# A change to a kernel

A Trainium2 kernel in Tile. Each change is traced through the code before it is run; then its result is given, and at the end why.

## The inputs

From the reference program:

~~~python
kernel_name = 'mk_recurrent_d1_jaxref_r4_d0d26a'
~~~

The reference program's inputs, by name, type and shape:

~~~text
L0_attn_x: float32 [16, 512, 256]
L0_attn_v_w: float32 [256, 256]
L0_attn_v_b: float32 [256]
L0_attn_out_w: float32 [256, 256]
L0_attn_out_b: float32 [256]
L0_attn_qmod_w: float32 [256, 16]
L0_attn_qmod_b: float32 [16]
L0_attn_kmod_w: float32 [256, 16]
L0_attn_kmod_b: float32 [16]
L0_attn_gate_w: float32 [256, 256]
L0_attn_gate_b: float32 [256]
L0_attn_mod_w: float32 [256, 128]
L0_attn_mod_b: float32 [128]
L0_attn_mod_basis: float32 [8, 16, 16]
L0_attn_freqs: float32 [16, 16, 8, 2]
L0_attn_amps: float32 [16, 16, 8]
L0_attn_phases: float32 [16, 16, 8]
L0_attn_cq_w: float32 [256, 128]
L0_attn_ck_w: float32 [256, 128]
L0_attn_ffn_w1: float32 [256, 1024]
L0_attn_ffn_b1: float32 [1024]
L0_attn_ffn_w2: float32 [1024, 256]
L0_attn_ffn_b2: float32 [256]
L0_attn_ln1_g: float32 [256]
L0_attn_ln1_b: float32 [256]
L0_attn_ln2_g: float32 [256]
L0_attn_ln2_b: float32 [256]
L0_ffn_w_gate: float32 [704, 256]
L0_ffn_w_up: float32 [704, 256]
L0_ffn_w_down: float32 [256, 704]
~~~

## The kernel

This version passes the check below.

~~~python
import math
from contextlib import ExitStack
import numpy as np
import concourse.bass as bass
import concourse.tile as tile
from concourse import mybir
from concourse.masks import make_identity
from concourse._compat import with_exitstack
F32 = mybir.dt.float32
I32 = mybir.dt.int32
F32R = mybir.dt.float32r
AF = mybir.ActivationFunctionType
ALU = mybir.AluOpType
AX = mybir.AxisListType
PSUM = bass.MemoryType.PSUM
DRAM = bass.MemoryType.DRAM
B, S, D = 16, 512, 256
H, M, W, R = 16, 16, 8, 8
HD = D // H
I_FF = 704
D_FF = 4 * D
ALPHA, MIX, STEP_A = 3.0, 0.15, 6.0
P = 128
NT = S // P
NC = D // P
CR = 8
SLOT = 32
VS = HD + 1
KS = 4 * CR + 4
KM = KS + 2
RV = 640
NEG = -1.0e30
LN_EPS = 1e-5
ROUND = 12582912.0
TURN = 6.283185
LEVEL = 6291456.0
EXPONENT = 0x7F800000
UNDER = 1.0 + 2.0**-22
@with_exitstack
def tile_block(ctx: ExitStack, tc: tile.TileContext, a: dict, pos: bass.AP, win: bass.AP, out: bass.AP):
    nc = tc.nc
    in_order = mybir.DependencyInfo(mybir.DependencyClass.NoSync, mybir.DependencyReason.DATA)
    class InOrder:
        def __init__(self, engine, fixed):
            self.engine, self.fixed, self.last = engine, fixed, None
        def follow(self, i):
            if self.fixed:
                if self.last is not None:
                    tc.add_manual_dep(i.ins, self.last.name, in_order, reason="order of an engine")
                self.last = i.ins
            return i
        def __getattr__(self, name):
            op = getattr(self.engine, name)
            return lambda *args, **kw: self.follow(op(*args, **kw))
    pe, dve = InOrder(nc.tensor, True), InOrder(nc.vector, False)
    def row_to_partitions(pool, src, n, name, eng=None):
        t = pool.tile([P, n], F32, name=name, tag=name)
        (eng or nc.sync).dma_start(out=t, in_=src.partition_broadcast(P))
        return t
    keep = ctx.enter_context(tc.tile_pool(name="keep", bufs=1))
    dram = ctx.enter_context(tc.tile_pool(name="scratch", bufs=1, space=DRAM))
    rstd = [keep.tile([P, NT], F32, name=f"rs{b}", tag=f"rs{b}") for b in range(B)]
    nmr = [keep.tile([P, NT], F32, name=f"nmr{b}", tag=f"nmr{b}") for b in range(B)]
    ident = keep.tile([P, P], F32, name="ident", tag="ident")
    make_identity(nc, ident)
    mhalf = keep.tile([P, NT], F32, name="mhalf", tag="mhalf")
    nc.gpsimd.memset(mhalf, -0.5)
    rv = dram.tile([B, H, RV], F32, name="rv", tag="rv")
    sb = ctx.enter_context(tc.tile_pool(name="sb", bufs=1))
    ps_m = ctx.enter_context(tc.tile_pool(name="ps_m", bufs=1, space=PSUM))
    ps_s = ctx.enter_context(tc.tile_pool(name="ps_s", bufs=1, space=PSUM))
    ps_c = ctx.enter_context(tc.tile_pool(name="ps_c", bufs=1, space=PSUM))
    ps = ctx.enter_context(tc.tile_pool(name="ps", bufs=3, space=PSUM))
    def load_x(b, t=None):
        if t is None:
            t = sb.tile([P, NT, D + 2], F32, name=f"x_{b}", tag="x", bufs=2)
        nc.sync.dma_start(out=t[:, :, :D], in_=a["x"][b].rearrange("(t p) d -> p t d", p=P))
        return t
    def statistics(mv, src):
        st = sb.tile([P, nc.vector.BN_STATS_DIM], F32, name="st", tag="st", bufs=2)
        dve.bn_stats(st, src)
        dve.bn_aggr(mv, st)
    def inverse_deviation(rs, var):
        nc.gpsimd.tensor_scalar(rs, var, LN_EPS, None, ALU.add)
        nc.gpsimd.tensor_tensor(rs, rs, mhalf[:, : rs.shape[1]], ALU.pow)
    def statistics_of(b, x):
        for t in range(NT):
            statistics(x[:, t, D : D + 2], x[:, t, :D])
        inverse_deviation(rstd[b], x[:, :, D + 1])
        nc.gpsimd.tensor_scalar(nmr[b], x[:, :, D], -1.0, None, ALU.mult)
        nc.gpsimd.tensor_tensor(nmr[b], nmr[b], rstd[b], ALU.mult)
    def layernorm(src, mean, rs, gain, bias):
        dve.scalar_tensor_tensor(src, src, mean, gain, ALU.subtract, ALU.mult)
        dve.scalar_tensor_tensor(src, src, rs, bias, ALU.mult, ALU.add)
    x_first = load_x(0)
    FR = 2 * 32 + H
    pos_sb = sb.tile([FR, S], F32, name="pos_sb", tag="ct0")
    fr = sb.tile([FR, M * W], F32, name="fr", tag="xqT")
    fr2 = sb.tile([H, M * W, 2], F32, name="fr2", tag="sl", bufs=2)
    dve.memset(pos_sb, 0.0)
    dve.memset(fr, 0.0)
    nc.sync.dma_start(out=fr2, in_=a["freqs"].rearrange("h m w c -> h (m w) c"))
    nc.sync.dma_start(out=fr[64:FR, :], in_=a["phases"].rearrange("h m w -> h (m w)"))
    for c in range(3):
        nc.sync.dma_start(out=pos_sb[32 * c : 32 * c + H, :], in_=pos[c].partition_broadcast(H))
    wq = keep.tile([P, NC, P], F32, name="wq", tag="wq")
    wk = keep.tile([P, NC, P], F32, name="wk", tag="wk")
    wm = keep.tile([P, NC, 64], F32, name="wm", tag="wm")
    m_bias = keep.tile([64, 1], F32, name="m_bias", tag="m_bias")
    wv = keep.tile([P, NC, D], F32, name="wv", tag="wv")
    wo = keep.tile([P, NC, D], F32, name="wo", tag="wo")
    nc.gpsimd.memset(wm, 0.0)
    nc.gpsimd.memset(m_bias, 0.0)
    for w, name in ((wq, "cq_w"), (wk, "ck_w")):
        nc.scalar.dma_start(out=w, in_=a[name].rearrange("(c p) n -> p c n", p=P))
    for at, name in ((0, "qmod"), (32, "kmod")):
        nc.scalar.dma_start(out=wm[:, :, at : at + H], in_=a[name + "_w"].rearrange("(c p) n -> p c n", p=P))
        nc.scalar.dma_start(out=m_bias[at : at + H, :], in_=a[name + "_b"].rearrange("(h o) -> h o", o=1))
    nc.scalar.dma_start(out=wv, in_=a["v_w"].rearrange("(c p) n -> p c n", p=P))
    NF = D_FF // P
    w1 = keep.tile([P, NC, D_FF], F32, name="w1", tag="w1")
    w2 = keep.tile([P, NF, D], F32, name="w2", tag="w2")
    fb1 = keep.tile([P, NF], F32, name="fb1", tag="fb1")
    sums = keep.tile([P, P], F32R, name="sums", tag="sums")
    rows = keep.tile([P, 3, D], F32R, name="rows", tag="rows")
    NI = (I_FF + P - 1) // P
    i_rows = [min(P, I_FF - i * P) for i in range(NI)]
    wgT = keep.tile([P, NC, I_FF], F32, name="wgT", tag="wgT")
    wuT = keep.tile([P, NC, I_FF], F32, name="wuT", tag="wuT")
    wdT = keep.tile([P, NI, D], F32, name="wdT", tag="wdT")
    v_aug = [keep.tile([P, NT, H, VS], F32, name=f"va{i}", tag=f"va{i}") for i in range(2)]
    def fp4_stages(dst, src, n, width):
        nb = width // 16
        widest = 2 * D if width <= 2 * D else I_FF
        def temporary(name, columns):
            return sb.tile([P, widest // columns], F32, name=f"{name}{widest}", tag=f"{name}{widest}")[
                :n, : width // columns
            ]
        amax, scale, inv = (temporary(x, 16) for x in ("amax", "scale", "inv"))
        def blocks(t):
            return t.rearrange("p (n k) -> p n k", k=16)
        def per_block(t):
            return t.unsqueeze(2).to_broadcast([n, nb, 16])
        dve.tensor_reduce(amax, blocks(src), AX.X, ALU.max, apply_absolute_value=True)
        dve.tensor_scalar(inv, amax, UNDER / 6.0, UNDER * 1e-12, ALU.mult, ALU.max)
        dve.reciprocal(inv, inv)
        nc.gpsimd.tensor_tensor(blocks(dst), blocks(src), per_block(inv), ALU.mult)
        nc.gpsimd.tensor_scalar(scale, amax, 1.0 / 6.0, 1e-12, ALU.mult, ALU.max)
        yield
        m = sb.tile([P, I_FF], F32, name="m", tag="m")[:n, :width]
        dve.tensor_scalar(m.bitcast(I32), dst.bitcast(I32), EXPONENT, None, ALU.bitwise_and)
        dve.tensor_scalar(m, m, 1.0, LEVEL, ALU.max, ALU.mult)
        yield
        dve.tensor_tensor(dst, dst, m, ALU.add)
        yield
        dve.tensor_tensor(dst, dst, m, ALU.subtract)
        nc.gpsimd.tensor_tensor(blocks(dst), blocks(dst), per_block(scale), ALU.mult)
    def fp4(dst, src, n, width):
        for _ in fp4_stages(dst, src, n, width):
            pass
    def bank(name):
        return ps.tile([P, 512], F32, name=name, tag="mm")
    mm = pe.matmul
    def turn(dst, src, one=ident):
        pe.transpose(dst, src, one)
    mask = sb.tile([P, S], F32, name="mask", tag="mask")
    nc.gpsimd.memset(mask, 0.0)
    nc.gpsimd.affine_select(
        out=mask[:, S - P :], in_=mask[:, S - P :], pattern=[[-1, P]], compare_op=ALU.is_ge, fill=NEG,
        base=P - 1, channel_multiplier=-1,
    )
    q_d = [dram.tile([H, KS, S], F32, name=f"q_d{i}", tag=f"q_d{i}") for i in range(2)]
    k_d = [dram.tile([H, KM, S], F32, name=f"k_d{i}", tag=f"k_d{i}") for i in range(2)]
    units = sb.tile([2 * H, S], F32, name="units", tag="junk")
    dve.memset(units, 1.0)
    own = 4 * CR
    for i in range(2):
        for image, at in ((q_d[i], own + 2), (k_d[i], own), (k_d[i], own + 4)):
            nc.sync.dma_start(out=image[:, at : at + 2, :], in_=units)
    cp = ps_c.tile([P, S], F32, name="cp", tag="cp")
    dve.memset(cp, 0.0)
    xns, vas, gates = {}, {}, {}
    later = []
    def caught_up():
        while later:
            later.pop(0)()
    SHARED = (((0, 0),), ((1, 0), (3, 384)), ((2, 0),))
    def biased(acc, i, lhs, rhs):
        mm(acc, sums, rows[:, i, :], start=True, stop=False)
        for c in range(len(lhs)):
            mm(acc, lhs[c], rhs[c], start=False, stop=(c == len(lhs) - 1))
    def project(b, x):
        xn = sb.tile([P, NT, D], F32, name=f"xn_{b}", tag="xn", bufs=3)
        xns[b] = xn
        for t in range(NT):
            nc.scalar.activation(
                xn[:, t, :], x[:, t, :D], AF.Identity, bias=nmr[b][:, t : t + 1], scale=rstd[b][:, t : t + 1]
            )
        xnT = sb.tile([P, NC, S], F32, name=f"xnT_{b}", tag="xnT")
        for c in range(NC):
            tp = bank(f"xtp_{b}_{c}")
            for t in range(NT):
                turn(tp[:, t * P : (t + 1) * P], xn[:, t, c * P : (c + 1) * P])
            if b == 0:
                nc.scalar.activation(xnT[:, c, :], tp, AF.Copy, accum_out=pooled_first[:, c : c + 1])
            else:
                nc.scalar.copy(xnT[:, c, :], tp)
            yield 0.43
        def halves(name, tag):
            return tuple(
                sb.tile([P, S], F32R, name=f"{name}_{half}_{b}", tag=t, bufs=n)
                for half, t, n in (("hi", "hi", 2), ("lo", tag, 1))
            )
        def split(acc, hi, lo, flip, scale, bias, places):
            step = slice(None, None, -1) if flip else slice(None)
            if bias is None:
                nc.scalar.activation(hi[:, step], acc, AF.Copy, scale=scale)
                op, by = ALU.mult, scale
            else:
                nc.scalar.activation(hi[:, step], acc, AF.Identity, bias=bias)
                op, by = ALU.add, bias
            def rest():
                dve.scalar_tensor_tensor(lo[:, step], acc, by, hi[:, step].bitcast(F32), op, ALU.subtract)
                for half, to in zip((hi, lo), places):
                    for place in to:
                        nc.sync.dma_start(out=place, in_=half.bitcast(F32))
            later.append(rest)
        def projected(w, n):
            acc = bank(f"qk_{b}_{w.name}")
            for c in range(NC):
                mm(acc[:n], w[:, c, :], xnT[:, c, :], start=(c == 0), stop=(c == NC - 1))
            return acc
        qi, ki = q_d[b % 2], k_d[b % 2]
        def content(image, *which):
            return [image[:, CR * i : CR * (i + 1), :] for i in which]
        acc = projected(wq, P)
        split(acc, *halves("q", "hT" if b > 1 else "lo"), True, MIX / math.sqrt(8.0), None, (content(qi, 0, 1), content(qi, 2, 3)))
        yield 1.71
        acc = projected(wk, P)
        split(acc, *halves("k", "lo"), False, 1.0, None, (content(ki, 0, 2), content(ki, 1, 3)))
        yield 1.71
        acc = projected(wm, 64)
        hi, lo = halves("m", "lo")
        for p0, image, at, flip in ((0, qi, own, True), (32, ki, own + 2, False)):
            part = slice(p0, p0 + H)
            split(acc[part], hi[part], lo[part], flip, 1.0, m_bias[part, :], [[image[:, at + i, :]] for i in range(2)])
        yield 1.71
        va = v_aug[b % 2]
        vas[b] = va
        for t in range(NT):
            vp = bank(f"vp_{b}_{t}")
            biased(
                vp[:, :D], 0, [xnT[:, c, t * P : (t + 1) * P] for c in range(NC)], [wv[:, c, :] for c in range(NC)]
            )
            nc.scalar.copy(va[:, t, :, 0:HD], vp[:, :D].rearrange("p (h d) -> p h d", d=HD))
            yield 0.96
    def operands(b, g):
        qs, ks = [], []
        for pair in range(2):
            qT = sb.tile([P, S], F32R, name=f"qT_{b}_{g}_{pair}", tag="qT", bufs=4)
            kT = sb.tile([P, S], F32R, name=f"kT_{b}_{g}_{pair}", tag="kT", bufs=4)
            for i in range(2):
                h = 4 * g + 2 * pair + i
                nc.sync.dma_start(out=qT[64 * i : 64 * i + KS, :].bitcast(F32), in_=q_d[b % 2][h])
                nc.sync.dma_start(out=kT[64 * i : 64 * i + KM, :].bitcast(F32), in_=k_d[b % 2][h])
            qs.append(qT)
            ks.append(kT)
        mx = sb.tile([P, 4, NT], F32, name=f"mx_{b}_{g}", tag="mx", bufs=2)
        return qs, ks, mx
    def maxima(b, g, ops, step, pair):
        qs, ks, mx = ops
        acc = ps_m.tile([P, 2, S], F32, name=f"ms_{b}_{g}_{pair}_{step}", tag="ms")
        for t, at in SHARED[step]:
            n = S - t * P
            for i in range(2):
                p0 = 64 * i
                mm(
                    acc[:, i, at : at + n],
                    qs[pair][p0 : p0 + KS, t * P : (t + 1) * P],
                    ks[pair][p0 : p0 + KS, :n],
                    start=True,
                    stop=True,
                    skip_group_check=True,
                )
        for t, at in SHARED[step]:
            n = S - t * P
            for i in range(2):
                junk = sb.tile([P, S], F32, name=f"junk_{b}_{g}_{pair}_{i}_{t}", tag="junk")
                dve.tensor_tensor_reduce(
                    junk[:, :n], acc[:, i, at : at + n], mask[:, S - n :], 1.0, -3.0e38, ALU.add, ALU.max,
                    mx[:, 2 * pair + i, t : t + 1],
                )
    def subtracted(b, g, ops):
        qs, ks, mx = ops
        n = 4 * NT
        mp = bank(f"mp_{b}_{g}")
        turn(mp[:n, :P], mx.rearrange("p h t -> p (h t)"))
        hi = sb.tile([n, P], F32R, name=f"mhi_{b}_{g}", tag="mhi")
        lo = sb.tile([n, P], F32R, name=f"mlo_{b}_{g}", tag="mlo")
        nc.scalar.activation(hi, mp[:n, :P], AF.Copy, scale=-1.0)
        dve.scalar_tensor_tensor(lo, mp[:n, :P], -1.0, hi.bitcast(F32), ALU.mult, ALU.subtract)
        for pair in range(2):
            for i, half in enumerate((hi, lo)):
                nc.sync.dma_start(
                    out=qs[pair][KS + i :: 64, :].bitcast(F32).rearrange("h (t p) -> h t p", p=P),
                    in_=half[2 * pair * NT : 2 * (pair + 1) * NT, :].bitcast(F32),
                )
    def table_of(b, g):
        table = sb.tile([P, 4, S], F32, name=f"table_{b}_{g}", tag="table", bufs=2)
        line = rv[b, 4 * g, :]
        nc.sync.dma_start(out=table, in_=bass.AP(line.tensor, line.offset, [[1, P], [RV, 4], [1, S]]))
        return table
    def weights(b, g, ops, table, where, step, pair):
        qs, ks, mx = ops
        width = sum(S - j * P for j, at in SHARED[step])
        if pair == 0:
            pr = sb.tile([P, 4, width], F32, name=f"pr_{b}_{g}_{step}", tag=f"pr{step}", bufs=2 if step == 0 else 1)
            for j, at in SHARED[step]:
                where[j] = pr[:, :, at : at + S - j * P]
            where[NT + step] = pr
        pr = where[NT + step]
        acc = ps_s.tile([P, 2, S], F32, name=f"ws_{b}_{g}_{pair}_{step}", tag="ws")
        for j, at in SHARED[step]:
            n = S - j * P
            for i in range(2):
                p0 = 64 * i
                mm(
                    acc[:, i, at : at + n],
                    ks[pair][p0 : p0 + KM, j * P : (j + 1) * P],
                    qs[pair][p0 : p0 + KM, :n],
                    start=True,
                    stop=True,
                    skip_group_check=True,
                )
        nc.scalar.activation(pr[:, 2 * pair : 2 * pair + 2, :], acc[:, :, :width], AF.Exp)
        mine = slice(2 * pair, 2 * pair + 2)
        for j, at in SHARED[step]:
            part = where[j][:, mine, :]
            nc.gpsimd.tensor_tensor(part, part, table[:, mine, j * P :], ALU.mult)
    def context(b, g, where):
        for j in range(NT):
            n = S - j * P
            for i in range(4):
                mm(
                    cp[SLOT * i : SLOT * i + VS, :n],
                    vas[b][:, j, 4 * g + i, :],
                    where[j][:, i, :],
                    start=(j == 0),
                    stop=(j == NT - 1),
                    skip_group_check=True,
                )
        ct = sb.tile([P, S], F32, name=f"ct_{b}_{g}", tag=f"ct{g}")
        nc.scalar.copy(ct[:, ::-1], cp)
        return ct
    def output(b, h, cts, half, mv):
        cTs = {}
        def normal(t):
            tp = bank(f"ctp_{b}_{t}").rearrange("p (h s) -> p h s", s=SLOT)
            for g in range(H // 4):
                turn(tp[:, 4 * g : 4 * g + 4, :].rearrange("p h s -> p (h s)"), cts[g][:, t * P : (t + 1) * P])
            rinv = sb.tile([P, H], F32, name=f"rinv_{b}_{t}", tag="rinv", bufs=2)
            dve.reciprocal(rinv, tp[:, :, HD])
            cx = sb.tile([P, H, HD], F32, name=f"cx_{b}_{t}", tag="cx", bufs=3)
            dve.tensor_tensor(cx, tp[:, :, 0:HD], rinv.unsqueeze(2).to_broadcast([P, H, HD]), ALU.mult)
            return cx.rearrange("p h d -> p (h d)")
        def turned(t, cx):
            t2 = bank(f"ct2_{b}_{t}")
            for c in range(NC):
                turn(t2[:, c * P : (c + 1) * P], cx[:, c * P : (c + 1) * P])
            cTs[t] = sb.tile([P, D], F32, name=f"cT_{b}_{t}", tag="cx", bufs=3)
            nc.scalar.copy(cTs[t], t2[:, :D])
        def product(t):
            op = bank(f"op_{b}_{t}")
            cT = cTs[t]
            biased(op[:, :D], 1, [cT[:, c * P : (c + 1) * P] for c in range(NC)], [wo[:, c, :] for c in range(NC)])
            later.append(lambda: add(t, op))
        def add(t, op):
            dve.tensor_tensor(h[:, t, :], op[:, :D], h[:, t, :], ALU.add)
            statistics(mv[:, t, :], h[:, t, :])
        first, second = 2 * half, 2 * half + 1
        cx = normal(first)
        yield 0.43
        cx2 = normal(second)
        yield 0.43
        turned(first, cx)
        yield 0.21
        turned(second, cx2)
        yield 0.21
        product(first)
        yield 0.96
        product(second)
        yield 0.96
    def normalised(b, h, half, mv):
        rs = sb.tile([P, 2], F32, name=f"rs1_{b}_{half}", tag="rs1")
        inverse_deviation(rs, mv[:, 2 * half : 2 * half + 2, 1])
        for i in range(2):
            t = 2 * half + i
            layernorm(h[:, t, :], mv[:, t, 0:1], rs[:, i : i + 1], g1, b1)
            yield
    def turned_h(b, h, half):
        hT = sb.tile([P, NC, 2 * P], F32, name=f"hT_{b}_{half}", tag="hT")
        tp = bank(f"htp_{b}_{half}")
        for c in range(NC):
            for t in range(2):
                turn(tp[:, (2 * c + t) * P : (2 * c + t + 1) * P], h[:, 2 * half + t, c * P : (c + 1) * P])
        nc.scalar.copy(hT.rearrange("p c t -> p (c t)"), tp)
        return hT
    def expand(b, half, hT):
        acts = []
        for f in range(NF):
            fp = bank(f"f1_{b}_{half}_{f}")
            for c in range(NC):
                mm(fp[:, : 2 * P], w1[:, c, f * P : (f + 1) * P], hT[:, c, :], start=(c == 0), stop=(c == NC - 1))
            act = sb.tile([P, 2 * P], F32, name=f"act_{b}_{half}_{f}", tag="act", bufs=NF + 2)
            nc.scalar.activation(act, fp[:, : 2 * P], AF.Gelu, bias=fb1[:, f : f + 1])
            acts.append(act)
        return acts
    def contract(b, h, half, acts, mv):
        def add(t, f2):
            dve.tensor_tensor(h[:, t, :], f2[:, :D], h[:, t, :], ALU.add)
            statistics(mv[:, t, :], h[:, t, :])
        for t in range(2 * half, 2 * half + 2):
            f2 = bank(f"f2_{b}_{t}")
            at = (t % 2) * P
            mm(f2[:, :D], sums, rows[:, 2, :], start=True, stop=False)
            for f in range(NF):
                mm(f2[:, :D], acts[f][:, at : at + P], w2[:, f, :], start=False, stop=(f == NF - 1))
                if f % 2:
                    yield 0.88
            later.append(lambda t=t, f2=f2: add(t, f2))
    def finish(b, h, half, mv, gated):
        rs = sb.tile([P, 2], F32, name=f"rs2_{b}_{half}", tag="rs2")
        inverse_deviation(rs, mv[:, 2 * half : 2 * half + 2, 1])
        for i in range(2):
            t = 2 * half + i
            layernorm(h[:, t, :], mv[:, t, 0:1], rs[:, i : i + 1], g2, b2)
            xr = sb.tile([P, D], F32, name=f"xr_{b}_{t}", tag="xr", bufs=1)
            nc.sync.dma_start(out=xr, in_=a["x"][b, t * P : (t + 1) * P, :])
            gt = gated[:, t, :]
            nc.gpsimd.tensor_tensor(gt, gt, h[:, t, :], ALU.mult)
            nc.gpsimd.tensor_tensor(gt, gt, xr, ALU.add)
            nc.sync.dma_start(out=out[b, t * P : (t + 1) * P, :], in_=gt)
            yield
    HI = I_FF // 2
    def quantised(b, t, count):
        xq = sb.tile([P, 2, D], F32, name=f"xq_{b}_{t}", tag="xq", bufs=2)
        src = xns[b][:, t : t + count, :].rearrange("p t d -> p (t d)")
        return xq, fp4_stages(xq.rearrange("p t d -> p (t d)")[:, : count * D], src, P, count * D)
    def turned_x(b, t, xq):
        xq = xq[:, t % 2, :]
        tp = bank(f"xqtp_{b}_{t}")
        for c in range(NC):
            turn(tp[:, c * P : (c + 1) * P], xq[:, c * P : (c + 1) * P])
        xqT = sb.tile([P, D], F32, name=f"xqT_{b}_{t}", tag="xqT")
        nc.scalar.copy(xqT, tp[:, :D])
        return xqT
    def hidden(b, t, xqT):
        hid = sb.tile([P, I_FF], F32, name=f"hid_{b}_{t}", tag="hid", bufs=2)
        def halves():
            for s in range(2):
                cut = slice(s * HI, (s + 1) * HI)
                if s == 1:
                    both = ps_s.tile([P, 2, S], F32, name=f"gu_{b}_{t}", tag="ws")
                    gp, up = both[:, 0, :], both[:, 1, :]
                else:
                    gp, up = bank(f"gp_{b}_{t}"), bank(f"up_{b}_{t}")
                for wT, acc in ((wgT, gp), (wuT, up)):
                    for c in range(NC):
                        mm(
                            acc[:, :HI],
                            xqT[:, c * P : (c + 1) * P],
                            wT[:, c, cut],
                            start=(c == 0),
                            stop=(c == NC - 1),
                        )
                sl = sb.tile([P, HI], F32, name=f"sl_{b}_{t}_{s}", tag="sl", bufs=2)
                nc.scalar.activation(sl, gp[:, :HI], AF.Silu)
                dve.tensor_tensor(hid[:, cut], up[:, :HI], sl, ALU.mult)
                yield
        return hid, halves(), fp4_stages(hid, hid, P, I_FF)
    def turned_hidden(b, t, hq):
        hqT = sb.tile([P, NI, P], F32, name=f"hqT_{b}_{t}", tag="hqT")
        for first, count in ((0, 4), (4, 2)):
            tp = bank(f"hqtp_{b}_{t}_{first}")
            for i in range(count):
                n = i_rows[first + i]
                turn(tp[:n, i * P : (i + 1) * P], hq[:, (first + i) * P : (first + i) * P + n])
            full = sum(i_rows[first + i] == P for i in range(count))
            nc.scalar.copy(hqT[:, first : first + full, :].rearrange("p i t -> p (i t)"), tp[:, : full * P])
            if full < count:
                n = i_rows[first + full]
                nc.scalar.copy(hqT[:n, first + full, :], tp[:n, full * P : (full + 1) * P])
        return hqT
    def gate(b, t, hqT):
        dp = bank(f"dp_{b}_{t}")
        for i in range(NI):
            n = i_rows[i]
            mm(dp[:, :D], hqT[:n, i, :], wdT[:n, i, :], start=(i == 0), stop=(i == NI - 1))
        nc.scalar.activation(gates[b][:, t, :], dp[:, :D], AF.Silu)
    class Work:
        def __init__(self, pieces):
            self.pieces, self.left = pieces, 0.0
        def spend(self, budget):
            self.left += budget
            while self.left > 0.0:
                cost = next(self.pieces, None)
                if cost is None:
                    break
                self.left -= cost
    def take(pieces, count):
        for _ in range(count):
            yield next(pieces)
    amps_rows = sb.tile([H, M * W], F32, name="amps_rows", tag="mhi")
    nc.scalar.dma_start(out=amps_rows, in_=a["amps"].rearrange("h m w -> h (m w)"))
    def early(n, name):
        return sb.tile([P, D], F32, name=name, tag="act", bufs=NF + 2)[:n]
    gw = [early(P, f"gw{c}") for c in range(NC)]
    mw = early(P, "mw").rearrange("p (c n) -> p c n", c=NC)
    gb = early(B, "gb")
    mb = sb.tile([P, 1], F32, name="mb", tag="mb")
    basis = sb.tile([P, M], F32, name="basis", tag="basis")
    window = sb.tile([P, S], F32, name="window", tag="hT")
    zeros = sb.tile([P, 2, RV - S], F32, name="zeros", tag="mlo")
    for c in range(NC):
        nc.scalar.dma_start(out=gw[c], in_=a["gate_w"][c * P : (c + 1) * P, :])
    nc.scalar.dma_start(out=mw, in_=a["mod_w"].rearrange("(c p) n -> p c n", p=P))
    plain = sb.tile([1, 3, D], F32, name="plain", tag="pr1")
    low = sb.tile([1, 3, D], F32R, name="low", tag="hqT")
    for i, name in enumerate(("v_b", "out_b", "ffn_b2")):
        nc.scalar.dma_start(out=plain[:, i, :], in_=a[name].rearrange("(o n) -> o n", o=1))
    dve.memset(rows.bitcast(F32), 0.0)
    dve.memset(sums.bitcast(F32), 1.0)
    statistics_of(0, x_first)
    nc.scalar.copy(rows[0:1], plain)
    dve.tensor_tensor(low, plain, rows[0:1].bitcast(F32), ALU.subtract)
    nc.sync.dma_start(out=rows[1:2].bitcast(F32), in_=low.bitcast(F32))
    for t in v_aug:
        nc.gpsimd.memset(t, 1.0)
    pooled_first = sb.tile([P, NC], F32, name="pooled_first", tag="pooled_first")
    x_second = load_x(1)
    def raw_weights(name, parts):
        t = sb.tile([P, I_FF], F32, name=name, tag="hid", bufs=2)
        for to, cut, src in parts:
            nc.sync.dma_start(out=t[to, cut], in_=src)
        return t
    every = slice(0, P)
    def gate_and_up_weights():
        last, half = 5 * P, I_FF - 5 * P
        both = ((a["w_gate"], wgT), (a["w_up"], wuT))
        turning = None
        for i in range(6):
            if i < 4:
                (src, wT), first = both[i % 2], i // 2 * 2
                parts = [(every, slice(k * D, (k + 1) * D), src[(first + k) * P : (first + k + 1) * P, :]) for k in range(2)]
                places = [(wT[:, :, first * P : (first + 2) * P], 0, 2 * P)]
            elif i == 4:
                parts = [(every, slice(k * D, (k + 1) * D), both[k][0][last - P : last, :]) for k in range(2)]
                places = [(both[k][1][:, :, last - P : last], k * P, P) for k in range(2)]
            else:
                parts = [(slice(k * half, (k + 1) * half), slice(0, D), both[k][0][last:, :]) for k in range(2)]
                places = [(both[k][1][:, :, last:], k * half, half) for k in range(2)]
            width = D if i == 5 else 2 * D
            raw = raw_weights(f"raw_{i}", parts)
            fp4(raw[:, :width], raw[:, :width], P, width)
            if turning is not None:
                turn_weights(*turning)
            turning = (i, raw, width, places)
            yield 0.43
        turn_weights(*turning)
        yield 0.2
    def turn_weights(i, raw, width, places):
        tp = bank(f"wtp_{i}")
        rows_ = width // NC
        for k in range(width // D):
            for c in range(NC):
                turn(tp[:, c * rows_ + k * P : c * rows_ + (k + 1) * P], raw[:, k * D + c * P : k * D + (c + 1) * P])
        for to, at, n in places:
            nc.scalar.copy(to, tp[:, :width].rearrange("p (c n) -> p c n", c=NC)[:, :, at : at + n])
    gate_and_up = gate_and_up_weights()
    next(gate_and_up)
    beginning = project(0, x_first)
    for _ in take(beginning, 5):
        caught_up()
    ops = operands(0, 0)
    def banded(name, free, pattern, base, width):
        t = sb.tile([P] + free, F32, name=name, tag=name)
        nc.gpsimd.memset(t, 1.0)
        nc.gpsimd.affine_select(
            out=t, in_=t, pattern=pattern, compare_op=ALU.is_ge, fill=0.0, base=base, channel_multiplier=1
        )
        nc.gpsimd.affine_select(
            out=t, in_=t, pattern=[[-k, n] for k, n in pattern], compare_op=ALU.is_ge, fill=0.0,
            base=width - 1 - base, channel_multiplier=-1,
        )
        return t
    of_head = banded("of_head", [H // 2], [[-M, H // 2]], 0, M)
    of_mod = banded("of_mod", [H], [[-R, H]], 0, R)
    of_gate = banded("of_gate", [2, 2 * M], [[M * W, 2], [-W, 2 * M]], 0, W)
    nc.gpsimd.dma_start(out=gb, in_=a["gate_b"].partition_broadcast(B))
    nc.gpsimd.dma_start(out=mb, in_=a["mod_b"].rearrange("(p o) -> p o", o=1))
    for r in range(R):
        nc.gpsimd.dma_start(out=basis[r::R, :], in_=a["mod_basis"][r])
    nc.gpsimd.dma_start(out=window, in_=win.partition_broadcast(P))
    nc.gpsimd.memset(zeros, 0.0)
    nc.gpsimd.dma_start(
        out=rv.rearrange("b h u -> (b h) u").rearrange("(p n) u -> p n u", n=2)[:, :, S:RV], in_=zeros
    )
    own_rows = sb.tile([FR, H], F32, name="own_rows", tag="mdT")
    dve.memset(own_rows, 0.0)
    for c in range(3):
        at = slice(32 * c, 32 * c + H)
        nc.scalar.copy(own_rows[at, :], ident[at, at])
        if c < 2:
            nc.scalar.copy(fr[at, :], fr2[:, :, c])
    nc.scalar.activation(pos_sb, pos_sb, AF.Copy, scale=1.0 / (2.0 * math.pi))
    frs = sb.tile([FR, H, M * W], F32, name="frs", tag="pr0", bufs=2)
    dve.tensor_tensor(
        frs, fr.unsqueeze(1).to_broadcast([FR, H, M * W]), own_rows.unsqueeze(2).to_broadcast([FR, H, M * W]), ALU.mult
    )
    ap = bank("amps_ps")
    turn(ap[:, :H], amps_rows, ident[:H, :H])
    amp = sb.tile([P, H, 2 * M], F32, name="amp", tag="junk")
    dve.tensor_tensor(
        amp.rearrange("p (k e) q -> p k e q", e=2),
        ap[:, :H].rearrange("p (k e) -> p k e", e=2).unsqueeze(3).to_broadcast([P, H // 2, 2, 2 * M]),
        of_gate.unsqueeze(1).to_broadcast([P, H // 2, 2, 2 * M]),
        ALU.mult,
    )
    mod = early(P, "mod").rearrange("p (h m) -> p h m", m=M)
    dve.tensor_tensor(
        mod, basis.unsqueeze(1).to_broadcast([P, H, M]), of_mod.unsqueeze(2).to_broadcast([P, H, M]), ALU.mult
    )
    def gate_tables(first, n, pT):
        md = bank(f"md_{first}")
        for c in range(NC):
            mm(md[:, :n], mw[:, c, :], pT[:, c, :], start=(c == 0), stop=(c == NC - 1))
        yield 0.5
        mdT = sb.tile([P, B], F32, name=f"mdT_{first}", tag="mdT")
        dve.tensor_scalar(mdT[:, :n], md[:, :n], mb, None, ALU.add)
        gp = bank(f"gl_{first}")
        for c in range(NC):
            mm(gp[:n, : H * M], pT[:, c, :], gw[c], start=(c == 0), stop=False)
        mm(gp[:n, : H * M], mdT[:, :n], mod.rearrange("p h m -> p (h m)"), start=False, stop=True)
        flat = early(n, f"gl_{first}")
        gl = flat.rearrange("b (h m) -> b h m", m=M)
        dve.tensor_tensor(flat, gp[:n, : H * M], gb[:n], ALU.add)
        mx = sb.tile([B, H], F32, name=f"gmx_{first}", tag="gmx")[:n]
        dve.tensor_reduce(mx, gl, AX.X, ALU.max)
        dve.tensor_tensor(gl, gl, mx.unsqueeze(2).to_broadcast([n, H, M]), ALU.subtract)
        nc.scalar.activation(gl, gl, AF.Exp)
        sm = sb.tile([B, H], F32, name=f"gsm_{first}", tag="gsm")[:n]
        dve.tensor_reduce(sm, gl, AX.X, ALU.add)
        dve.reciprocal(sm, sm)
        dve.tensor_tensor(gl, gl, sm.unsqueeze(2).to_broadcast([n, H, M]), ALU.mult)
        yield 0.6
        gT = bank(f"gT_{first}")
        for c in range(2):
            turn(gT[:, c * B : c * B + n], flat[:, c * P : (c + 1) * P], ident[:n, :n])
        yield 0.2
        own = early(P, f"own_{first}").rearrange("p (c n) -> p c n", c=2)
        dens = sb.tile([P, 2, S], F32, name=f"dens_{first}", tag="table", bufs=2)
        rows_ = H // 2 * n
        for c in range(2):
            mine = own[:, c, :rows_]
            dve.tensor_tensor(
                mine.rearrange("p (h b) -> p h b", b=n),
                gT[:, c * B : c * B + n].unsqueeze(1).to_broadcast([P, H // 2, n]),
                of_head.unsqueeze(2).to_broadcast([P, H // 2, n]),
                ALU.mult,
            )
            kn = bank(f"kern_{first}_{c}")
            mm(kn[:rows_], mine, kernels[:, c, :], start=True, stop=True)
            nc.scalar.activation(dens[:rows_, c, :], kn[:rows_], AF.Sigmoid, scale=STEP_A)
            dve.scalar_tensor_tensor(
                dens[:rows_, c, :], dens[:rows_, c, :], ALPHA, window[:rows_], ALU.mult, ALU.mult
            )
        nc.scalar.activation(dens[:rows_], dens[:rows_], AF.Exp)
        for c in range(2):
            nc.sync.dma_start(
                out=rv[first : first + n, c * H // 2 : (c + 1) * H // 2, 0:S].rearrange("b h u -> h b u"),
                in_=dens[:rows_, c, :],
            )
    pT_first = sb.tile([P, NC, 1], F32, name="pT_first", tag="pT_first")
    dve.tensor_scalar(pT_first[:, :, 0], pooled_first, 1.0 / S, None, ALU.mult)
    kernels = sb.tile([P, 2, S], F32, name="kernels", tag="gated", bufs=2)
    tables = gate_tables(0, 1, pT_first)
    next(gate_and_up)
    kps = [bank(f"kernels_ps{c}") for c in range(2)]
    rests = {}
    for k in range(H // 2 + 1):
        if k < H // 2:
            pool, tag = ((ps_m, "ms"), (ps_s, "ws"))[k % 2]
            arg = pool.tile([P, 2, S], F32, name=f"arg{k}", tag=tag)
            for e in range(2):
                mm(arg[:, e, :], frs[:, 2 * k + e, :], pos_sb, start=True, stop=True)
            rests[k] = sb.tile([P, 2, S], F32, name=f"rest{k}", tag="table", bufs=2)
            dve.tensor_scalar(rests[k], arg, ROUND, None, ALU.add)
            dve.scalar_tensor_tensor(rests[k], rests[k], -ROUND, arg, ALU.add, ALU.subtract)
        if k in (1, 3, 5):
            next(tables)
        if k in (2, 4, 6, 8):
            next(gate_and_up)
        if k > 0:
            k -= 1
            tag, bufs = (("pr1", 1), ("gated", 2))[k % 2]
            sines = sb.tile([P, 2, S], F32, name=f"sines{k}", tag=tag, bufs=bufs)
            nc.scalar.activation(sines, rests[k], AF.Sin, scale=-TURN)
            acc, row = kps[k // 4], 2 * M * (k % 4)
            for e in range(2):
                mm(
                    acc[row : row + 2 * M, :], amp[:, 2 * k + e, :], sines[:, e, :],
                    start=(e == 0), stop=(e == 1), skip_group_check=True,
                )
            if k % 4 == 3:
                nc.scalar.copy(kernels[:, k // 4, :], acc)
    for _ in tables:
        pass
    for i in range(6):
        maxima(0, 0, ops, i // 2, i % 2)
        next(beginning, None)
    subtracted(0, 0, ops)
    xq, stages = quantised(0, 0, 2)
    for _ in stages:
        pass
    def down_weights():
        for c in range(NC):
            raw = raw_weights(f"raw_d{c}", [(every, slice(0, I_FF), a["w_down"][c * P : (c + 1) * P, :])])
            for _ in fp4_stages(raw, raw, P, I_FF):
                yield 0.3
            yield 0.3
            for first, count in ((0, 4), (4, 2)):
                tp = bank(f"wtp_d{c}_{first}")
                for i in range(count):
                    n = i_rows[first + i]
                    turn(tp[:n, i * P : (i + 1) * P], raw[:, (first + i) * P : (first + i) * P + n])
                full = sum(i_rows[first + i] == P for i in range(count))
                cols = slice(c * P, (c + 1) * P)
                nc.scalar.copy(
                    wdT[:, first : first + full, cols], tp[:, : full * P].rearrange("p (i n) -> p i n", n=P)
                )
                if full < count:
                    n = i_rows[first + full]
                    nc.scalar.copy(wdT[:n, first + full, cols], tp[:n, full * P : (full + 1) * P])
            yield 1.3
    nc.scalar.dma_start(out=fb1, in_=a["ffn_b1"].rearrange("(c p) -> p c", p=P))
    g1 = row_to_partitions(keep, a["ln1_g"], D, "g1")
    b1 = row_to_partitions(keep, a["ln1_b"], D, "b1")
    g2 = row_to_partitions(keep, a["ln2_g"], D, "g2")
    b2 = row_to_partitions(keep, a["ln2_b"], D, "b2")
    nc.sync.dma_start(out=wo, in_=a["out_w"].rearrange("(c p) n -> p c n", p=P))
    pooled = early(B - 1, "pooled")
    seconds, spread = {}, {}
    def read(b):
        statistics_of(b, seconds[b])
        spread[b] = sb.tile([P, NT, B - 1], F32, name=f"spread_{b}", tag="spread", bufs=6)
        nc.gpsimd.memset(spread[b], 0.0)
        nc.gpsimd.tensor_copy(spread[b][:, :, b - 1], rstd[b])
    def pool_of(b):
        acc = bank(f"pooled_{b}")[: B - 1]
        for t in range(NT):
            mm(acc[:, : D + 1], spread[b][:, t, :], seconds[b][:, t, : D + 1], start=(t == 0), stop=(t == NT - 1))
        shift = sb.tile([B, 1], F32, name=f"shift_{b}", tag="shift")[: B - 1]
        nc.scalar.copy(shift, acc[:, D : D + 1])
        if b == 1:
            dve.tensor_scalar(pooled, acc[:, :D], shift, None, ALU.subtract)
        else:
            dve.scalar_tensor_tensor(pooled, acc[:, :D], shift, pooled, ALU.subtract, ALU.add)
    def load_ahead(b):
        place = None
        if b % 4 > 1:
            place = (w1, w2)[b % 2].rearrange("p c n -> p (c n)")[:, : NT * (D + 2)]
            place = place.rearrange("p (t d) -> p t d", t=NT)
        seconds[b] = load_x(b, place)
    def means(first, last):
        for b in range(first, last + 1):
            if b + 2 < B:
                read(b + 2)
            pool_of(b)
            if b + 4 < B:
                load_ahead(b + 4)
            yield 1.8
    def gates_of_rest():
        tp = bank("pooled_tp")
        for c in range(NC):
            turn(tp[:, c * B : c * B + B - 1], pooled[:, c * P : (c + 1) * P], ident[: B - 1, : B - 1])
        pT = sb.tile([P, NC, B - 1], F32, name="pT", tag="pT")
        nc.scalar.activation(
            pT, tp[:, : NC * B].rearrange("p (c b) -> p c b", b=B)[:, :, : B - 1], AF.Copy, scale=1.0 / S
        )
        yield from gate_tables(1, B - 1, pT)
    seconds[1] = x_second
    read(1)
    for b in (2, 3, 4):
        load_ahead(b)
    read(2)
    STEPS = 4 * B
    BURSTS = 6
    waiting, hq, cts, turned_hs, acts, coming, mv = None, None, [], {}, {}, None, None
    xqs = {0: xq}
    stages = iter(())
    dve.fixed = True
    for s in range(STEPS + NT):
        b, g = divmod(s, H // 4)
        old = b - 1
        attends, has_old = s < STEPS, b > 0
        following = divmod(s + 1, H // 4) if s + 1 < STEPS else None
        if waiting is not None:
            cts.append(context(*waiting))
            waiting = None
        def pieces():
            nonlocal coming, mv
            if g == 0:
                if b + 1 < B:
                    coming = project(b + 1, x_second if b == 0 else load_x(b + 1))
                    yield from take(coming, 2)
                if has_old:
                    mv = sb.tile([P, NT, 2], F32, name=f"mv1_{old}", tag="mv1")
                    leaving = output(old, xns[old], cts[:4], 0, mv)
                    yield from take(leaving, 1)
                    if b + 1 < B:
                        yield from take(coming, 1)
                    yield from take(leaving, 2)
                    if b + 1 < B:
                        yield from take(coming, 1)
                    yield from leaving
                    if not attends:
                        yield from output(old, xns[old], cts[:4], 1, mv)
                else:
                    yield from gate_and_up
                    yield from take(coming, 2)
                    yield from down_weights()
            elif g == 1:
                if has_old and attends:
                    leaving = output(old, xns[old], cts[:4], 1, mv)
                    yield from take(leaving, 1)
                    if b + 1 < B:
                        yield from take(coming, 1)
                    yield from take(leaving, 2)
                    if b + 1 < B:
                        yield from take(coming, 1)
                    yield from leaving
                if b + 1 < B:
                    yield from take(coming, 1 if has_old else 3)
                if has_old:
                    turned_hs[0] = turned_h(old, xns[old], 0)
                    yield 0.43
                else:
                    yield from means(1, 5)
            elif has_old:
                if g == 2:
                    mv = sb.tile([P, NT, 2], F32, name=f"mv2_{old}", tag="mv2")
                    if b + 1 < B:
                        yield from coming
                yield from contract(old, xns[old], g - 2, acts[g - 2], mv)
                if g == 2:
                    turned_hs[1] = turned_h(old, xns[old], 1)
                    yield 0.43
            else:
                if g == 2:
                    yield from coming
                yield from means(5 * g - 4, 5 * g)
                if g == 3:
                    yield from gates_of_rest()
        if attends and g == 0:
            gates[b] = sb.tile([P, NT, D], F32, name=f"gated_{b}", tag="gated", bufs=2)
        work = Work(pieces())
        budget = (7.5, 7.3, 9.5, 7.1)[g] / BURSTS
        if attends:
            table, where = table_of(b, g), {}
            if following:
                ahead = operands(*following)
            for i in range(BURSTS):
                if following:
                    maxima(*following, ahead, i // 2, i % 2)
                weights(b, g, ops, table, where, i // 2, i % 2)
                next(stages, None)
                caught_up()
                work.spend(budget)
            waiting = (b, g, where)
        for _ in stages:
            pass
        for _ in work.pieces:
            caught_up()
        caught_up()
        if s == NT - 1:
            for w, name in ((w1, "ffn_w1"), (w2, "ffn_w2")):
                nc.sync.dma_start(out=w, in_=a[name].rearrange("(c p) n -> p c n", p=P))
        if has_old and (g == 1 or not attends):
            cts = cts[4:]
        if attends:
            xqT = turned_x(b, g, xqs[s // 2])
        if hq is not None:
            hqT = turned_hidden(*before, hq)
        if following:
            subtracted(*following, ahead)
        norms = iter(())
        if has_old:
            if g < 2:
                norms = (
                    _ for half in ((g,) if attends else (0, 1) if g == 0 else ()) for _ in normalised(old, xns[old], half, mv)
                )
            else:
                norms = finish(old, xns[old], g - 2, mv, gates[old])
        gating = (before, hqT) if hq is not None else None
        hq = None
        if attends:
            hq, halves, stages = hidden(b, g, xqT)
            before = (b, g)
            ops = ahead
            next(halves)
            next(norms, None)
            next(norms, None)
            next(halves)
        if gating:
            gate(*gating[0], gating[1])
        if has_old and g in (1, 2):
            acts[g - 1] = expand(old, g - 1, turned_hs[g - 1])
        next(stages, None)
        for _ in norms:
            pass
        pair = {1: (b, 2), 2: (b + 1, 0)}.get(g)
        if pair and pair[0] < B:
            xqs[(4 * pair[0] + pair[1]) // 2], more = quantised(*pair, 2)
            next(more)
            stages = (_ for run in (stages, more) for _ in run)
        if g in (1, 2) or not attends:
            for _ in stages:
                pass
_ATTN = [
    "x", "v_w", "v_b", "out_w", "out_b", "qmod_w", "qmod_b", "kmod_w", "kmod_b", "gate_w", "gate_b",
    "mod_w", "mod_b", "mod_basis", "freqs", "amps", "phases", "cq_w", "ck_w", "ffn_w1", "ffn_b1",
    "ffn_w2", "ffn_b2", "ln1_g", "ln1_b", "ln2_g", "ln2_b",
]
_INS = {f"L0_attn_{n}": n for n in _ATTN} | {f"L0_ffn_{n}": n for n in ("w_gate", "w_up", "w_down")}
def _shape_constants():
    d = np.arange(S - 1, -1, -1).astype(np.float32)
    p1 = d / np.float32(S)
    p2 = np.sign(d) * np.sqrt(d + np.float32(1e-6)) / np.float32(math.sqrt(S))
    pos = np.stack([p1, p2, np.ones_like(d)]).astype(np.float32)
    win = np.exp(-(d**2) / np.float32(2.0 * (S / 4.0) ** 2)).astype(np.float32)
    return pos, win
def kernel(**inputs):
    import concourse.bacc as _bacc
    from concourse.bass_utils import run_bass_kernel_spmd as _run
    nc = _bacc.Bacc("TRN2", target_bir_lowering=False, num_devices=1)
    arrays, args = {}, {}
    def add(name, value):
        value = np.ascontiguousarray(value)
        arrays[f"in_{name}_dram"] = value
        return nc.dram_tensor(
            f"in_{name}_dram", value.shape, mybir.dt.from_np(value.dtype), kind="ExternalInput"
        ).ap()
    for name, short in _INS.items():
        args[short] = add(name, inputs[name])
    pos, win = (add(n, v) for n, v in zip(("pos", "win"), _shape_constants()))
    out = nc.dram_tensor("out_0_dram", (B, S, D), F32, kind="ExternalOutput").ap()
    with tile.TileContext(nc) as tc:
        tile_block(tc, args, pos, win, out)
    r = _run(nc, [arrays], core_ids=[0])
    return r.results[0]["out_0_dram"]
~~~

## The check

Each version is built for the chip and then run in the instruction-level simulator with its race detector on. The run must end, and the outputs must be finite and agree with the reference within bounds. A version can fail by a data race, a semaphore race, a deadlock, NaN or inf, wrong values, a read of memory that it has not written, or a refusal by the build. The simulator fills memory that was never written with NaN and refuses most reads of bytes that still belong to an earlier tile. Tile gives a tile its slot at its first write; tiles of one tag take their slots in the order in which the code first writes them, while other ready work may be reordered; a deadlock over slots is found when the kernel is built. The race detector takes semaphore waits and drains, with what follows from them, as order. Queue order serves between TensorE's matmuls and transposes, except in the row-tile case below; on another engine it does not order a compute instruction's write after an earlier compute instruction's read, whatever the distance. It also counts as data races, when nothing orders them, two engines on one PSUM bank and 32-partition quadrant, reads included; two matmuls from different row tiles of one tiling mode into one bank and quadrant; and two Pool instructions in which different Q7 cores both read or both write the same 16 partitions, the cores being counted from each operand's start partition. A wait on an engine's compute instruction covers its earlier compute instructions. Most reads of SBUF or PSUM bytes last written under another tensor's name are refused, padding included.

## Change 1, to the kernel above

~~~diff
--- before.py
+++ after.py
@@ -425,15 +425,16 @@
             mm(f2[:, :D], sums, rows[:, 2, :], start=True, stop=False)
             for f in range(NF):
                 mm(f2[:, :D], acts[f][:, at : at + P], w2[:, f, :], start=False, stop=(f == NF - 1))
+                if f == NF - 1:
+                    later.append(lambda t=t, f2=f2: add(t, f2))
                 if f % 2:
                     yield 0.88
-            later.append(lambda t=t, f2=f2: add(t, f2))
     def finish(b, h, half, mv, gated):
-        rs = sb.tile([P, 2], F32, name=f"rs2_{b}_{half}", tag="rs2")
-        inverse_deviation(rs, mv[:, 2 * half : 2 * half + 2, 1])
         for i in range(2):
             t = 2 * half + i
-            layernorm(h[:, t, :], mv[:, t, 0:1], rs[:, i : i + 1], g2, b2)
+            rs = sb.tile([P, 1], F32, name=f"rs2_{b}_{t}", tag="rs2", bufs=2)
+            inverse_deviation(rs, mv[:, t, 1:2])
+            layernorm(h[:, t, :], mv[:, t, 0:1], rs, g2, b2)
             xr = sb.tile([P, D], F32, name=f"xr_{b}_{t}", tag="xr", bufs=1)
             nc.sync.dma_start(out=xr, in_=a["x"][b, t * P : (t + 1) * P, :])
             gt = gated[:, t, :]
@@ -807,8 +808,9 @@
         if waiting is not None:
             cts.append(context(*waiting))
             waiting = None
+        down = None
         def pieces():
-            nonlocal coming, mv
+            nonlocal coming, mv, down
             if g == 0:
                 if b + 1 < B:
                     coming = project(b + 1, x_second if b == 0 else load_x(b + 1))
@@ -816,12 +818,6 @@
                 if has_old:
                     mv = sb.tile([P, NT, 2], F32, name=f"mv1_{old}", tag="mv1")
                     leaving = output(old, xns[old], cts[:4], 0, mv)
-                    yield from take(leaving, 1)
-                    if b + 1 < B:
-                        yield from take(coming, 1)
-                    yield from take(leaving, 2)
-                    if b + 1 < B:
-                        yield from take(coming, 1)
                     yield from leaving
                     if not attends:
                         yield from output(old, xns[old], cts[:4], 1, mv)
@@ -851,7 +847,8 @@
                     mv = sb.tile([P, NT, 2], F32, name=f"mv2_{old}", tag="mv2")
                     if b + 1 < B:
                         yield from coming
-                yield from contract(old, xns[old], g - 2, acts[g - 2], mv)
+                down = contract(old, xns[old], g - 2, acts[g - 2], mv)
+                yield from take(down, NF // 2) if g == 3 and attends else down
                 if g == 2:
                     turned_hs[1] = turned_h(old, xns[old], 1)
                     yield 0.43
@@ -864,7 +861,7 @@
         if attends and g == 0:
             gates[b] = sb.tile([P, NT, D], F32, name=f"gated_{b}", tag="gated", bufs=2)
         work = Work(pieces())
-        budget = (7.5, 7.3, 9.5, 7.1)[g] / BURSTS
+        budget = (4.1 if has_old else 7.5, 6.4, 10.0, 3.6 if has_old else 7.1)[g] / BURSTS
         if attends:
             table, where = table_of(b, g), {}
             if following:
@@ -873,12 +870,9 @@
                 if following:
                     maxima(*following, ahead, i // 2, i % 2)
                 weights(b, g, ops, table, where, i // 2, i % 2)
-                next(stages, None)
                 caught_up()
                 work.spend(budget)
             waiting = (b, g, where)
-        for _ in stages:
-            pass
         for _ in work.pieces:
             caught_up()
         caught_up()
@@ -908,24 +902,36 @@
             before = (b, g)
             ops = ahead
             next(halves)
-            next(norms, None)
-            next(norms, None)
+            if g != 3:
+                next(norms, None)
+                next(norms, None)
             next(halves)
+            next(stages)
+            if has_old and g == 0 and b + 1 < B:
+                for _ in take(coming, 2):
+                    caught_up()
+                caught_up()
+            if has_old and g == 3:
+                next(norms)
+                for _ in down:
+                    pass
+                caught_up()
         if gating:
             gate(*gating[0], gating[1])
         if has_old and g in (1, 2):
             acts[g - 1] = expand(old, g - 1, turned_hs[g - 1])
-        next(stages, None)
-        for _ in norms:
-            pass
+        if not attends:
+            for _ in norms:
+                pass
         pair = {1: (b, 2), 2: (b + 1, 0)}.get(g)
         if pair and pair[0] < B:
             xqs[(4 * pair[0] + pair[1]) // 2], more = quantised(*pair, 2)
             next(more)
             stages = (_ for run in (stages, more) for _ in run)
-        if g in (1, 2) or not attends:
-            for _ in stages:
-                pass
+        for _ in stages:
+            pass
+        for _ in norms:
+            pass
 _ATTN = [
     "x", "v_w", "v_b", "out_w", "out_b", "qmod_w", "qmod_b", "kmod_w", "kmod_b", "gate_w", "gate_b",
     "mod_w", "mod_b", "mod_basis", "freqs", "amps", "phases", "cq_w", "ck_w", "ffn_w1", "ffn_b1",
~~~

### Trace

**Step 1. The hunks in order.**
- `contract`: `later.append(...)` moves from after the f loop to `f == NF - 1`, before that trip's yield. It touches `f2` (tag "mm", 3 banks), `h` and `mv`.
- `finish`: one `rs` [P,2] per half becomes one [P,1] per t, tag "rs2", bufs=2.
- The loop gains `down = None`, and `pieces` gains a nonlocal.
- In the g == 0 pieces, the two interleaved `take(coming, 1)` are gone.
- For g >= 2, `down` holds the contract generator. With g == 3 and attends, only `NF // 2` items are taken.
- New budgets. `next(stages, None)` and the drain of `stages` leave the burst part.
- After `hidden`: `next(stages)`, two items of `coming` at g == 0, and at g == 3 one norm followed by the rest of `down`.
- The tail drains `stages` on every step, then `norms`.

**Step 2. Does the split of `contract` cut at the right place?** NF = 8, so each t yields at f = 1, 3, 5, 7, four times. `take(down, 4)` stops at the yield after f = 7 of t = 2. The append is now ahead of that yield, so add(2) is in `later`, and the `caught_up()` after the bursts runs it. The post section then does `next(norms)`, which is `finish` with t = 2: it reads `mv[:, 2, 1:2]` and `h[:, 2, :]`, both written by add(2). Then `for _ in down` resumes, leaves t = 2 without a second append, and opens `f2` for t = 3. At f = 7 add(3) is appended, and `caught_up()` follows. The final `for _ in norms` handles t = 3. Each add runs exactly once and before its reader.

**Step 3. Conditional and scope.** `yield from take(...) if g == 3 and attends else down` parses as `yield from (A if cond else B)`. For g == 2, or for s = 66 and 67, the whole generator runs. At s = 67 (b = 16, g = 3) the post block under `if attends` is skipped and `down` was already drained. For b = 0 and g = 3 `down` stays None, and `if has_old and g == 3` skips it. `down = None` in the loop body gives the nonlocal its binding.

**Step 4. Operands of the new `rs`.** `inverse_deviation(rs, mv[:, t, 1:2])` gives [P,1] in and out, and `mhalf[:, :1]` matches. All are SBUF operands starting at partition 0, legal on Pool, so core k keeps the same 16 partitions. `layernorm` takes `rs` as a [P,1] scalar at `dve`. Two slots with each reader in the same trip never block. The growth is a few tens of bytes.

**Step 5. Are all nine items of `project` still consumed in time?** Items are: two turns, q, k, m, v0 to v3. For b >= 1:
- g = 0 takes the two turns in the bursts, then q and k after `hidden`.
- g = 1 takes m, v0 and v1.
- g = 2 drains v2 and v3.

`operands(b+1, 0)` is issued in step (b, 3), after every DMA into `q_d` and `k_d`. The image being overwritten, index (b+1) % 2, was last read by `operands(b-1, 3)` in step (b-1, 2). For b = 15 both places are guarded by `b + 1 < B`. For b = 0 the branch is unchanged and the post block needs `has_old`.

**Step 6. Slots of q's and k's halves.** q takes "hi" (2 slots) and "hT" (1 slot) for projected batches above 1; k takes "hi" and "lo". In the post block `for _ in take(coming, 2): caught_up()` runs each rest before the next item. The previous "hT" user is `turned_h(…, 1)`, last read by `expand` in step (b-1, 2), or for b = 1 `window`, last read through `gates_of_rest` in step (0, 3). The next is `turned_h(…, 0)` in step (b, 1). No overlap remains in code order. `xnT` is held from g = 0 to g = 2 with one writer per batch, as its readers require.

**Step 7. Could the "mm" banks run out with the new budgets?** A deferred rest or add holds a bank between calls of `caught_up`.
- g = 0, b >= 1, 4.1/6 = 0.683 per burst, costs .43 .43 .43 .43 .21 .21 .96 .96: two items in each of bursts 1 to 3, then product(first) in burst 4 and product(second) in burst 5. One held bank at most.
- g = 1, 1.067: burst 1 does normal and m, leaving −1.073; burst 2 nothing; burst 3 normal, turned, v0; burst 4 turned, product; burst 5 product; burst 6 v1. One held.
- g = 2, 1.667: v2 and v3; then two contract items per burst, the add appended at the end of bursts 3 and 5; burst 6 runs turned_h with nothing held.
- g = 3, 0.6: four contract items, one held.

In the post block, `gp` and `up` of the first half are two banks and are read before anything further; the second half uses `ws`. The q and k accumulators, and f2 of t = 3, come singly. Three banks suffice.

**Step 8. Can the fixed orders of TensorE and VectorE form a cycle with the moved work?** The moved matmuls and their rests are emitted in the same place, matmul first, VectorE second. The only slot whose old readers come after the new tile's write in code order is `ct0`: `context(b, 0)` at the top of step (b, 1) against `normal` of half 1 in that step's pieces. Its writer is `nc.scalar.copy`, which carries no fixed order, and the turns that free it precede the next `context` on TensorE. The change leaves those turns in that step's pieces, so no new edge closes that loop.

**Step 9. `stages`.** `next(stages)` falls on the generator just returned by `hidden`, after both halves wrote `hid`, so it has an item and reads complete data. At g = 1 and 2 `next(more)` runs quantised's first stage on tags of width 512, while `hid` uses width 704. "m" has one slot: the chain finishes `hid` before `more` begins its second stage. Nothing of `stages` survives the step, and `turned_hidden` and `turned_x` read finished tiles on the next one. The first stage of `more` is the only one reading `xns`, before `output` or layernorm alter that batch.

**Step 10. `norms` and "act".** At g = 0, 1 and 2 two `next` calls run both tiles, at g = 0 and 1 before `turned_h` of the following step needs them. When not attending, norms drain at once; for s = 64 both halves do. The eight `acts` of half 1 are read by t = 3 before the next `expand` in step (b+1, 1), within ten slots. `gates[old]` was completed by `gate(old, 3)` in step (b, 0), well ahead of `finish`.

**Step 11. Weighing.** No fault was found. The riskiest new access is the early `finish` of t = 2 in step (b, 3), reading `mv[:, 2, :]` and `h[:, 2, :]` while t = 3 is not contracted. It is closed by the append under `if f == NF - 1:` ahead of the yield, with `caught_up()` after the bursts. The forecast is that the version passes; the leftover risk lies in slot scheduling around the moved projection.

Verdict before the run: it passes the check (chance of passing: 88 in 100).

### Result

The version passed the check.

## Why change 1 passed

A near version read memory that it had not written, or went out of bounds:

~~~text
RuntimeError: Attempt to read data for sbuf tensor mv2_0_2718 (id: 586) accessed memory that's uninitialized
~~~

From that version to this one:

~~~diff
--- before.py
+++ after.py
@@ -426,7 +426,8 @@
             for f in range(NF):
                 mm(f2[:, :D], acts[f][:, at : at + P], w2[:, f, :], start=False, stop=(f == NF - 1))
+                if f == NF - 1:
+                    later.append(lambda t=t, f2=f2: add(t, f2))
                 if f % 2:
                     yield 0.88
-            later.append(lambda t=t, f2=f2: add(t, f2))
     def finish(b, h, half, mv, gated):
         for i in range(2):
~~~

The change makes `finish` read tile t = 2 before t = 3 is contracted. In an attending step with g == 3, `take(down, NF // 2)` asks for 4 items. `NF` is 8 and `if f % 2:` yields after f = 1, 3, 5 and 7, so the generator is suspended at the yield after f = 7 of t = 2. In the passing version `later.append(lambda t=t, f2=f2: add(t, f2))` stands ahead of that yield. At 0.6 per burst and 0.88 per item the fourth item is taken in burst 5, so the `caught_up()` inside burst 6 runs `statistics(mv[:, t, :], h[:, t, :])`, well before `next(norms)` traces `inverse_deviation(rs, mv[:, t, 1:2])`.

In the near version the append followed the whole f loop, so it waited for a fifth resume. That resume came only in `for _ in down:`, after `next(norms)`. Nothing had then written `mv[:, 2, :]`. The message names `mv2_0`, the tile made by `name=f"mv2_{old}"` with old = 0, which fits the first such step: b = 1, g = 3. The message does not name the reading instruction; it is likely the Pool `tensor_scalar` in `inverse_deviation`. The deciding rule is the generator order in the code, together with the check's refusal of unwritten bytes. Tile orders a read only after writes already traced, so it could not repair this.

On a chip. No chip run of this version is shown, and a pass in the simulator leaves that open.

The trace in hindsight. The forecast was right. Step 2 decided it: it placed the stop "at the yield after f = 7 of t = 2", put the append ahead of it, and checked that t = 2 gets no second append on resuming. The near run confirms the importance of that position. The bank and budget counts of step 7, recounted, hold: 0.683, 1.067, 1.667 and 0.6 per burst, with four contract items taken at g == 3. One detail is false: steps 2 and 11 let the `caught_up()` after the bursts run add(2), but by step 7's own budget of 0.6 the append falls in burst 5 and the `caught_up()` of burst 6 runs it. The order before `next(norms)` is the same, so the forecast does not change. The pass also settles for the build the doubts over slots in steps 6 to 8, left as "slot scheduling around the moved projection".

To carry over. When a generator is cut by an item count and a consumer runs at the cut, check whether the statement that queues the producer stands before or after the yield where it stops.
